# A change to a kernel

A Trainium2 kernel in raw Bass. Each change is traced through the code before it is run; then its result is given, and at the end why.

## The inputs

From the reference program:

~~~python
kernel_name = 'mk_seq_postln_d1_jaxref_r8_7f47a7'
~~~

The reference program's inputs, by name, type and shape:

~~~text
L0_attn_x_BSE: float32 [4, 1024, 128]
L0_attn_w_q: float32 [128, 16, 64]
L0_attn_w_k: float32 [128, 16, 64]
L0_attn_w_v: float32 [128, 16, 64]
L0_attn_w_o: float32 [128, 16, 64]
L0_ffn_W_exp: float32 [128, 512]
L0_ffn_b_exp: float32 [512]
L0_ffn_up_weights: float32 [9, 256, 2, 2]
L0_ffn_up_bias: float32 [512]
L0_ffn_down_weights: float32 [9, 256, 2, 2]
L0_ffn_W_con: float32 [512, 128]
L0_ffn_b_con: float32 [128]
L0_ffn_down_bias: float32 [128]
~~~

## The kernel

This version passes the check below. Parts that the changes do not touch are left out, as marked.

~~~python
from contextlib import ExitStack
import concourse.bass as bass
from concourse import mybir
from concourse.alu_op_type import AluOpType as ALU
ACT = mybir.ActivationFunctionType
F32 = mybir.dt.float32
F32R = mybir.dt.float32r
AX_X = mybir.AxisListType.X
P = 128
B, S, D = 4, 1024, 128
H, K = 16, 64
PAIRS = H // 2
UNITS = B * PAIRS
TILES = S // P
CH = 512
CHUNKS = S // CH
TPC = CH // P
# ... lines 18 to 25 stand in the diff
NS = len(STEPS)
START = [max(0, kt * P - qc * CH) for qc, kt in STEPS]
DIAG = [kt >= TPC * qc for qc, kt in STEPS]
ND = sum(DIAG)
ADDS = [kt > 0 for _, kt in STEPS]
NA = sum(ADDS)
LAG = 2
PRING = 3
# ... lines 34 to 39 left out
MAXES = [("max", ((h, 0, 0), (h, 1, 0))) for h in range(2)]
MAXES += [("max", ((h, qt, 0),)) for qt in range(2, TPC) for h in range(2)]
CHUNK0_MAXES = len(MAXES)
MAXES += [("max", ((0, TPC, 1), (1, TPC, 1)))]
MAXES += [("max", ((h, qt, part),)) for qt in range(TPC, TILES) for part in range(2) for h in range(2)
# ... lines 45 to 61 stand in the diff
NWORK = 4
NF = sum(map(len, FILL))
PREFETCH = [(f, 1) for f in EARLY] + [(f, 1) for fs in FILL for f in fs if f[0] != "norm" and f not in EARLY]
PREFETCH += [(f, 2) for f in EARLY]
OUT_TILES = (2, 2, 2, 2)
assert sum(OUT_TILES) == TILES and all(TPC % n == 0 for n in OUT_TILES) and len(OUT_TILES) == NWORK and NF % NWORK == 0
PER_BATCH = PAIRS * NF + NWORK
NSC = 2
assert 2 * NS % NSC == 0
class At:
    def __init__(self, c, cb=0, cj=0, b=None, j=None):
        self.c, self.cb, self.cj, self.b, self.j = c, cb, cj, b, j
    def __add__(self, n):
        return At(self.c + n, self.cb, self.cj, self.b, self.j)
    def times(self, n):
        return At(self.c * n, self.cb * n, self.cj * n, self.b, self.j)
    def bank(self):
        assert self.cb % NWORK == 0 and self.cj % NWORK == 0
        return self.c % NWORK
    def uses(self):
        return At(self.c // NWORK, self.cb // NWORK, self.cj // NWORK, self.b, self.j)
    def value(self):
        v = 0
        if self.b is not None and self.cb:
            v = self.b * self.cb
        if self.j is not None and self.cj:
            v = self.j * self.cj + v
# ... lines 89 to 101 stand in the diff
    ctx = ExitStack()
    with ctx:
        def sb(name, shape, dt=F32):
            return ctx.enter_context(nc.sbuf_tensor(name, shape, dt))
        def sem(name):
            return ctx.enter_context(nc.semaphore(name))
        X = sb("X", [P, B * TILES, D])
        XTH = sb("XTH", [P, B * S], F32R)
        XTL = sb("XTL", [P, B * S], F32R)
        WQKV = sb("WQKV", [P, 3, H * K])
        WOT = sb("WOT", [P, PAIRS, D])
        OT = sb("OT", [P, PAIRS, S])
# ... lines 114 to 117 left out
        PR = sb("PR", [P, PRING, 2, CH])
        SUM = sb("SUM", [P, CHUNKS, 2, CH])
        VP = sb("VP", [P, 2, TILES, 2 * K])
        VT = sb("VT", [P, CHUNKS, CH])
        WST = sb("WST", [P, 2, 3, P], F32R)
        CMASK = sb("CMASK", [P, CH])
        IDN = sb("IDN", [P, P])
        ONES = sb("ONES", [P, K])
        R0 = sb("R0", [P, CH])
        R = sb("R", [P, CH])
# ... lines 128 to 130 left out
        MV = sb("MV", [P, B * TILES, 2])
        MVT = sb("MVT", [P, TPC, 2])
        BS = sb("BS", [P, TPC, 6])
        RSTD = sb("RSTD", [P, B * TILES])
        HALF = sb("HALF", [P, B * TILES])
        W1 = sb("W1", [P, HID])
# ... lines 137 to 157 stand in the diff
        O = [ctx.enter_context(nc.psum_tensor(f"O{i}", [P, CH], F32)) for i in range(2)]
# ... lines 159 to 165 stand in the diff
        idn_set = sem("idn_set")
        pool_passed, dve_passed = sem("pool_passed"), sem("dve_passed")
        pool_self, dve_self = sem("pool_self"), sem("dve_self")
        laid_made, laid_copied, xt_hi = sem("laid_made"), sem("laid_copied"), sem("xt_hi")
        half_set, eps_added = sem("half_set"), sem("eps_added")
        brow_made, rstd_made, w2_made, w2_copied = sem("brow_made"), sem("rstd_made"), sem("w2_made"), sem("w2_copied")
        weights_hi, weights_lo = sem("weights_hi"), sem("weights_lo")
        work_ready = sem("work_ready")
        work_free = [sem(f"work_free{i}") for i in range(NWORK)]
        qk_hi = sem("qk_hi")
        dup_landed = [sem("dup_landed0"), sem("dup_landed1")]
        ln_made, recip_made, inverse_made = sem("ln_made"), sem("recip_made"), sem("inverse_made")
        negm_made, nrow_made, m_landed = sem("negm_made"), sem("nrow_made"), sem("m_landed")
        scores_ready, exp_done, mask_done = sem("scores_ready"), sem("exp_done"), sem("mask_done")
        pv_done, add_done, o_free = sem("pv_done"), sem("add_done"), sem("o_free")
        h1_added, stats_made = sem("h1_added"), sem("stats_made")
        aggregated = sem("aggregated")
        x1_made, x1t_made, x1t_copied = sem("x1_made"), sem("x1t_made"), sem("x1t_copied")
        hid_ready, gelu_done, y_ready, h2_made = sem("hid_ready"), sem("gelu_done"), sem("y_ready"), sem("h2_made")
# ... lines 185 to 206 stand in the diff
            return made
        def tokens_of(b, j, par, ahead):
            if j is None:
# ... lines 210 to 220 left out
        def prob(s, n=None):
            qc, kt = STEPS[s]
            n = CH - START[s] if n is None else n
            return SUM[:, qc, :, 0:n] if kt == 0 else PR[:, s % PRING, :, 0:n]
        block = ctx.enter_context(nc.Block())
        @block.sync
        def _(sp):
# ... lines 228 to 243 stand in the diff
                    cols = slice(c * CH, (c + 1) * CH)
                    sp.wait_ge(qk_hi, (f_unit.times(2 * CHUNKS) + (2 * c + 1)).value())
                    for h, src, dst in ((0, A, Bh), (1, Bh, A)):
                        sp.dma_start(QH[dst, par, h, cols].bitcast(F32), QH[src, par, h, cols].bitcast(F32))\
                            .then_inc(dup_landed[c], 16)
                    sp.wait_ge(qk_hi, (f_unit.times(2 * CHUNKS) + (2 * c + 2)).value())
                    for h, half in ((0, A), (1, Bh)):
                        sp.dma_start(KH1[half, par, h, cols].bitcast(F32), KHL[half, par, h, cols].bitcast(F32))\
                            .then_inc(dup_landed[c], 16)
            def rows(par, f_unit):
                sp.wait_ge(nrow_made, (f_unit + 1).value())
                for h in range(2):
                    row = K if h == 0 else 0
# ... lines 257 to 288 stand in the diff
                             X[:, g * TPC:(g + 1) * TPC, :]).then_inc(out_stored, 16)
            sp.wait_ge(out_stored, 16 * B * CHUNKS)
        @block.gpsimd
        def _(pool):
            nc.gpsimd.memset(IDN[:], 0.0).then_inc(pool_self, 1)
            nc.gpsimd.memset(CMASK[:], 0.0).then_inc(pool_self, 1)
            pool.wait_ge(pool_self, 1)
# ... lines 296 to 298 left out
            nc.gpsimd.affine_select(out=CMASK[:, CH - P:], in_=CMASK[:, CH - P:], compare_op=ALU.is_ge, fill=LOWEST,
                                    base=0, pattern=[[-1, P]], channel_multiplier=1).then_inc(consts_set, 1)
# ... lines 301 to 304 left out
            pool.wait_ge(ones_rows_set, 1)
            nc.gpsimd.memset(KH1[0:K, :, 1, :].bitcast(F32), 1.0).then_inc(ones_rows_set, 1)
            pool.wait_ge(ones_rows_set, 2)
# ... lines 308 to 318 stand in the diff
            nc.gpsimd.tensor_tensor(BROW[:, :], BROW[:, :], up_b_row, ALU.add).then_inc(brow_made, 1)
            fill = nc.gpsimd.to_reg(0.0)
            def mask(unit, s):
                if not DIAG[s]:
                    return
                pool.wait_ge(exp_done, (unit.times(2 * NS) + (2 * s + 2 + EXP_CREDIT)).value())
                pool.sem_inc(pool_passed, 1)
# ... lines 326 to 328 left out
            def add(unit, s):
# ... lines 330 to 334 left out
                else:
                    pool.wait_ge(exp_done, (unit.times(2 * NS) + (2 * s + 2 + EXP_CREDIT)).value())
                pool.wait_ge(pv_done, (unit.times(NS) + (FIRST_OF[qc] + 1 + PV_CREDIT)).value())
# ... lines 338 to 356 stand in the diff
                nc.gpsimd.tensor_scalar(rs, MV[:, lo:hi, 1], EPS, None, ALU.add).then_inc(eps_added, 1)
                deviations[0] += 1
                pool.wait_ge(eps_added, deviations[0])
                nc.gpsimd.tensor_tensor(rs, rs, HALF[:, 0:hi - lo], ALU.pow).then_inc(rstd_made, 1)
            pool.wait_ge(pv_done, NS * UNITS + PV_CREDIT)
            for n in range(POOL_STAGES):
# ... lines 363 to 378 stand in the diff
                deviation(g * TPC, (g + 1) * TPC)
        @block.tensor
        def _(pe):
            def lay(n):
                what, g = LAY[n]
                if what == "x":
                    pe.wait_ge(in_x[g >= CHUNKS], 16)
                    tiles = [X[:, g * TPC + i, :] for i in range(TPC)]
                elif what == "wo":
                    pe.wait_ge(in_wo, 16)
                    tiles = [wo_nat[:, (g * TPC + i) * P:(g * TPC + i + 1) * P] for i in range(TPC)]
                else:
                    pe.wait_ge(in_con, 16)
                    tiles = [wcon_nat[:, i, :] for i in range(HT)]
                if n >= 4:
                    pe.wait_ge(laid_copied, n - 3)
                for i, tile in enumerate(tiles):
                    t = nc.tensor.transpose(lay_banks[n % 4][:, i * P:(i + 1) * P], tile, IDN[:])
                t.then_inc(laid_made, 1)
# ... lines 398 to 404 left out
            def evacuated(at):
                pe.wait_ge(work_free[at.bank()], (at.uses() + 1).value())
# ... lines 407 to 442 left out
            def norm(f, w, unit):
# ... lines 444 to 448 left out
            def scores(unit, par, s, between):
                qc, kt = STEPS[s]
                q0, n = qc * CH + START[s], CH - START[s]
                for h in range(2):
                    use = 2 * s + h
                    dst = SC[use % NSC][:, 0:n]
                    pe.wait_ge(exp_done, (unit.times(2 * NS) + (use + 1)).value())
                    nc.tensor.matmul(dst, KHL[:, par, h, kt * P:(kt + 1) * P], QH[:, par, h, q0:q0 + n],
                                     start=True, stop=False)
                    if s == 0 and h == 0:
                        pe.wait_ge(m_landed, ((unit + 1).times(32)).value())
                    nc.tensor.matmul(dst, KH1[:, par, h, kt * P:(kt + 1) * P], QL[:, par, h, q0:q0 + n],
                                     start=False, stop=True).then_inc(scores_ready, 1)
                    if h == 0:
                        between()
            def pv(unit, par, s):
                qc, kt = STEPS[s]
                n = CH - START[s]
                if kt == 0:
                    pe.wait_ge(o_free, (unit.times(CHUNKS) + (qc + 1)).value())
                if DIAG[s]:
                    pe.wait_ge(mask_done, (unit.times(ND) + diags_until(s + 1)).value())
                else:
                    pe.wait_ge(exp_done, (unit.times(2 * NS) + (2 * s + 2 + EXP_CREDIT)).value())
                p = prob(s)
                for h in range(2):
# ... lines 475 to 483 stand in the diff
                    def fill(k):
                        for f, n, ahead in mine[:k]:
                            filler(f, base + n, unit + (ahead - 1), (par + ahead) % 2, tokens_of(b, j, par, ahead), numbers)
                        del mine[:k]
                    scores(unit, par, s, lambda: fill(1))
# ... lines 489 to 495 stand in the diff
                unit = At(PAIRS - 1, PAIRS, 0, b)
                for s in range(NS - LAG, NS):
                    pv(unit, 1, s)
                at = flush_base(b)
                tile = 0
                for n, tiles in enumerate(OUT_TILES):
                    if n == 1:
                        norm(("norm", 1, 0), take_work(at), unit)
                        at = at + 1
                    pe.wait_ge(o_free, At((PAIRS - 1) * CHUNKS + tile // TPC + 1 + O_CREDIT, PAIRS * CHUNKS, 0, b).value())
                    w = take_work(at)
                    for i in range(tiles):
                        tok = (tile + i) * P
                        for pr in range(PAIRS):
                            t = nc.tensor.matmul(w[:, i * P:(i + 1) * P], OT[:, pr, tok:tok + P], WOT[:, pr, :],
                                                 start=pr == 0, stop=pr == PAIRS - 1)
                    t.then_inc(work_ready, 1)
                    tile += tiles
                    at = at + 1
# ... lines 515 to 522 stand in the diff
            for i in range(HT):
                t = nc.tensor.matmul(lay_banks[len(LAY) % 4][:, i:i + 1], BROW[:, i * P:(i + 1) * P], ONES[0:1, 0:1],
                                     start=True, stop=True)
# ... lines 526 to 538 stand in the diff
                    if i == 0 and g >= 2:
                        pe.wait_ge(x1t_copied, g - 1)
                    t = nc.tensor.transpose(O[g % 2][:, i * P:(i + 1) * P], X[:, g * TPC + i, :], IDN[:])
                t.then_inc(x1t_made, 1)
            def up(g):
                pe.wait_ge(x1t_copied, g + 1)
                for t_ in range(HT):
                    if g > 0:
                        pe.wait_ge(gelu_done, (g - 1) * HT + t_ + 1)
                    nc.tensor.matmul(hid_banks[t_], W1[:, t_ * P:(t_ + 1) * P], x1T[g % 2], start=True,
                                     stop=True).then_inc(hid_ready, 1)
            def down(g):
                pe.wait_ge(gelu_done, (g + 1) * HT)
                if g >= 2:
                    pe.wait_ge(h2_made, g - 1)
                for i in range(TPC):
                    for t_ in range(HT):
# ... lines 556 to 564 stand in the diff
                    transpose_x1(g + 2)
                if g == DOWN_LAG:
                    pe.wait_ge(down_done, 3 * STAGES)
                    for i in range(HT):
                        t = nc.tensor.transpose(WORK[1][:, i * P:(i + 1) * P], w2t[:, i * P:(i + 1) * P], IDN[:])
# ... lines 570 to 576 left out
        def _(act):
            def hi(dst, src):
                return nc.scalar.activation(dst, src, ACT.Copy)
            def stage_weights(col):
                w = hi(WST[:, 0, :, :], WQKV[:, :, bass.ds(col, P)])
                w.then_inc(weights_hi, 1)
            nc.scalar.preload_act_table_set("natural_log_exp_and_others")
            def lay(n):
                act.wait_ge(laid_made, n + 1)
                hi(XTH[:, n * CH:(n + 1) * CH], lay_banks[n % 4]).then_inc(xt_hi, 1)
# ... lines 587 to 590 left out
            def evacuate(f, at, unit, nxt):
# ... lines 592 to 610 left out
                elif f[0] == "norm":
                    _, qc, back = f
# ... lines 613 to 617 left out
                    nc.scalar.activation(R0[:, :], R0[:, :], ACT.Exp, scale=-1.0).then_inc(recip_made, 1)
            def exp(unit, s, h):
                qc, kt = STEPS[s]
                n, use = CH - START[s], 2 * s + h
                act.wait_ge(scores_ready, (unit.times(2 * NS) + (use + 1)).value())
                if h == 0 and kt == 0:
                    act.wait_ge(o_free, (unit.times(CHUNKS) + (qc + 1)).value())
                elif h == 0:
                    act.wait_ge(pv_done, (unit.times(NS) + (s + 1 - PRING + PV_CREDIT)).value())
# ... lines 627 to 641 stand in the diff
                    if not mine:
                        exp(unit, s, 1)
# ... lines 644 to 661 stand in the diff
                    if t_ == 0 and g > DOWN_LAG:
                        act.wait_ge(y_ready, g - DOWN_LAG)
                    nc.scalar.activation(G[g % (DOWN_LAG + 1)][:, t_, :], hid_banks[t_], ACT.Gelu,
                                         bias=BIAS1[:, t_:t_ + 1]).then_inc(gelu_done, 1)
        @block.vector
        def _(dve):
            links = [0]
            def link(op):
                links[0] += 1
                op.then_inc(dve_self, 1)
                dve.wait_ge(dve_self, links[0])
# ... lines 673 to 677 left out
            def lay(n):
                what, g = LAY[n]
                bank = lay_banks[n % 4]
                if what == "x":
                    dve.wait_ge(xt_hi, n + 1)
                    op = lo(XTL[:, g * CH:(g + 1) * CH], bank, XTH[:, g * CH:(g + 1) * CH])
                else:
                    dve.wait_ge(laid_made, n + 1)
                    if what == "wo":
                        op = nc.vector.tensor_scalar(WOT[:, g * TPC:(g + 1) * TPC, :],
                                                     bank.rearrange("p (t d) -> p t d", t=TPC), -1.0, None, ALU.mult)
                    else:
                        op = nc.vector.tensor_copy(w2t, bank)
                op.then_inc(laid_copied, 1)
            def compose_up(n):
# ... lines 693 to 703 stand in the diff
            def stage_low(col, staged):
                dve.wait_ge(weights_hi, staged.value())
                lo(WST[:, 1, :, :], WQKV[:, :, bass.ds(col, P)], WST[:, 0, :, :]).then_inc(weights_lo, 1)
            stage_low(0, At(1))
            for cr, n in ((exp_done, EXP_CREDIT), (pv_done, PV_CREDIT), (o_free, O_CREDIT)):
                dve.sem_inc(cr, n)
            def consume(f, at, unit, nxt, pair=None):
                w = WORK[at.bank()]
                free = work_free[at.bank()]
                if f[0] == "proj" and f[1] < 2:
                    _, n, c = f
                    done = {(0, 0): 1, (1, 0): 2, (0, 1): 3, (1, 1): 4}[(n, c)]
# ... lines 716 to 752 left out
                elif f[0] == "norm":
                    _, qc, back = f
                    norms = (unit + -back).times(CHUNKS) + qc
                    dve.wait_ge(recip_made, (norms + 1).value())
                    nc.vector.tensor_tensor(R[:, :], w[:, :], R0[:, :], ALU.mult).then_inc(free, 1)
                    dve.wait_ge(free, (at.uses() + 1).value())
                    nc.vector.scalar_tensor_tensor(R[:, :], R[:, :], 2.0, R0[:, :], ALU.subtract,
                                                   ALU.mult).then_inc(inverse_made, 1)
# ... lines 761 to 801 stand in the diff
                for n, tiles in enumerate(OUT_TILES):
# ... lines 803 to 808 stand in the diff
                    nc.vector.tensor_tensor(xs, w, xs, ALU.add).then_inc(work_free[at.bank()], 1)
                    dve.wait_ge(work_free[at.bank()], (at.uses() + 1).value())
                    dve.sem_inc(dve_passed, 1)
# ... lines 812 to 814 left out
                    dve.wait_ge(h1_added, b * TILES + (first + tiles))
                    dve.sem_inc(dve_passed, 1)
                    for i in range(tiles):
                        nc.vector.bn_aggr(MVT[:, i, :], BS[:, i, :]).then_inc(aggregated, 1)
                    dve.wait_ge(aggregated, b * TILES + (first + tiles))
                    nc.vector.tensor_copy(MV[:, bass.ds(b * TILES + first, tiles), :], MVT[:, 0:tiles, :])\
# ... lines 821 to 830 stand in the diff
                nc.vector.tensor_tensor(xs, WORK[g % 2][:, :].rearrange("p (t d) -> p t d", t=TPC), xs,
                                        ALU.add).then_inc(h2_made, 1)
                dve.wait_ge(h2_made, g + 1)
                for i in range(TPC):
                    nc.vector.bn_stats(BS[:, i, :], X[:, g * TPC + i, :]).then_inc(h1_added, 1)
# ... lines 836 to 872 stand in the diff
                if g >= DOWN_LAG:
                    residual(g - DOWN_LAG)
# ... lines 875 to 895 left out
    for i, (shape, dtype) in enumerate(_OUTS):
# ... lines 897 to 902 left out
~~~

## The check

Each version is built for the chip and then run in the instruction-level simulator with its race detector on. The run must end, and the outputs must be finite and agree with the reference within bounds. A version can fail by a data race, a semaphore race, a deadlock, NaN or inf, wrong values, a read of memory that it has not written, or a refusal by the build. The simulator fills memory that was never written with NaN and refuses most reads of bytes that still belong to an earlier tile.

## Change 1, to the kernel above

~~~diff
--- before.py
+++ after.py
@@ -18,8 +18,10 @@
 HID = 512
 HT = HID // P
 STAGES = 9
+BLOCK_STAGES = 7
+AHEAD = 3
 DOWN_LAG = 2
-POOL_STAGES = 5
+POOL_STAGES = 4
 EPS = 1e-5
 LOWEST = -3.0e38
 STEPS = [(qc, kt) for qc in range(CHUNKS) for kt in range(TPC * (qc + 1))]
@@ -45,17 +47,17 @@
           if (qt, part) != (TPC, 1)]
 FILL = [[] for _ in range(NS)]
 FILL[0] = [("proj", 1, 0), ("proj", 0, 1)]
-FILL[1] = [("proj", 1, 1), ("proj", 2, 1)]
-FILL[2] = [("vt", 0), ("norm", 1, 1), ("vt", 1)] + MAXES[0:2]
-FILL[3] = MAXES[2:6]
-FILL[4] = MAXES[6:9]
-FILL[5] = MAXES[9:12] + [("norm", 0, 0)]
-FILL[6] = MAXES[12:16]
-FILL[7] = MAXES[16:19]
-FILL[8] = MAXES[19:21]
+FILL[1] = [("proj", 1, 1), ("proj", 2, 1), ("norm", 1, 1), ("vt", 0)]
+FILL[2] = [("vt", 1)] + MAXES[0:4]
+FILL[3] = MAXES[4:7]
+FILL[4] = MAXES[7:10]
+FILL[5] = MAXES[10:13] + [("norm", 0, 0)]
+FILL[6] = MAXES[13:17]
+FILL[7] = MAXES[17:18]
+FILL[8] = MAXES[18:21]
 FILL[9] = [("mt",)]
-FILL[10] = [("proj", 0, 0)]
-FILL[11] = [("proj", 2, 0)]
+FILL[10] = [("proj", 2, 0), ("proj", 0, 0)]
+FILL[11] = []
 EARLY = [("proj", 0, 0), ("proj", 2, 0)]
 LAST_PROJ = [f for fs in FILL for f in fs if f[0] == "proj" and f not in EARLY][-1]
 assert sum(f[0] == "max" for fs in FILL for f in fs) == len(MAXES)
@@ -89,13 +91,13 @@
         v = v + self.c
         return v
 def butterfly_op(eng, y, scratch, w, stage, rows, part):
-    s = 2 ** stage
+    s, width = 2 ** stage, y.shape[-1]
     pairs = y.rearrange("p (n i s) -> p n s i", i=2, s=s)
     w = w.rearrange("p (n s o i) -> p n s o i", s=s, o=2, i=2)
-    sides = [scratch[:, i * HID:(i + 1) * HID].rearrange("p (n s o) -> p n s o", s=s, o=2) for i in range(2)]
+    sides = [scratch[:, i * width:(i + 1) * width].rearrange("p (n s o) -> p n s o", s=s, o=2) for i in range(2)]
     if part == 2:
         return eng.tensor_tensor(pairs, sides[0], sides[1], ALU.add)
-    src = pairs[:, :, :, part:part + 1].broadcast_to([y.shape[0], HID // 2 // s, s, 2])
+    src = pairs[:, :, :, part:part + 1].broadcast_to([y.shape[0], width // 2 // s, s, 2])
     wt = w[:, :, :, :, part] if rows else w[:, :, :, part, :]
     return eng.tensor_tensor(sides[part], src, wt, ALU.mult)
 def post_norm_layer(nc, x, w_q, w_k, w_v, w_o, W_exp, b_exp, up_w, up_b, down_w, W_con, b_con, down_b, out):
@@ -137,21 +139,27 @@
         W2 = sb("W2", [P, HT, D])
         BC = sb("BC", [P, D])
         BIAS1 = sb("BIAS1", [P, HT])
-        stage_w = [OT[:, i, :] for i in range(PAIRS)] + [VP[:, 1].rearrange("p t k -> p (t k)")]
+        inner_w = [OT[0:HT, st // 4, st % 4 * 2 * P:(st % 4 + 1) * 2 * P] for st in range(BLOCK_STAGES)]
+        outer_w = [OT[0:1, 2 + i, :] for i in range(STAGES - BLOCK_STAGES)]
+        BLOCKS = R[0:HT, 0:P]
         w_raw = PR[:, :, :, :].rearrange("p a h c -> p (a h c)")
         wo_nat = w_raw[:, 0:1024]
         wcon_nat = w_raw[:, 1024:1536].rearrange("p (t d) -> p t d", t=HT)
         up_b_row = w_raw[0:1, 2048:2048 + HID]
         fly = SUM[:, :, :, :].rearrange("p a h c -> p (a h c)")
-        up_scratch, row_scratch = fly[:, 0:2 * HID], fly[0:1, 2 * HID:4 * HID]
+        block_scratch, row_scratch = fly[0:HT, 0:2 * P], fly[0:1, 0:2 * HID]
         down_row = w_raw[:, 2560:2560 + D]
-        BROW = R[0:1, :]
-        late_w = [WQKV[:, i, :] for i in range(3)] + [VP[:, i].rearrange("p t k -> p (t k)") for i in range(2)]
-        late_w += [PR[:, i].rearrange("p h c -> p (h c)") for i in range(3)] + [WQKV[:, 0, :]]
+        BROW = R0[0:1, :]
+        late = [WQKV[:, i, :] for i in range(3)] + [VT[:, :, :].rearrange("p c n -> p (c n)")]
+        up_w_slot = [late[n % 4] for n in range(STAGES)]
+        up_scratch = VP[:, 0].rearrange("p t k -> p (t k)")
+        down_w_slot = [VP[:, 1].rearrange("p t k -> p (t k)")] + [PR[:, i].rearrange("p h c -> p (h c)") for i in range(PRING)]
+        down_w_slot += late + [up_scratch]
+        assert len(down_w_slot) == STAGES
         down_scratch = SUM[:, 0].rearrange("p h c -> p (h c)")
         w2t = W2[:, :, :].rearrange("p t d -> p (t d)")
         ot_flat = OT[:, :, :].rearrange("p a s -> p (a s)")
-        x1T = [ot_flat[:, i * CH:(i + 1) * CH] for i in range(2)]
+        x1T = [CMASK[:, :], SUM[:, 1, 0, :]]
         G = [ot_flat[:, (2 + HT * i) * CH:(2 + HT * i + HT) * CH].rearrange("p (t c) -> p t c", t=HT)
              for i in range(DOWN_LAG + 1)]
         SC = [ctx.enter_context(nc.psum_tensor(f"SC{i}", [P, CH], F32)) for i in range(NSC)]
@@ -159,7 +167,8 @@
         WORK = [ctx.enter_context(nc.psum_tensor(f"WORK{i}", [P, CH], F32)) for i in range(NWORK)]
         in_x, in_w = [sem("in_x0"), sem("in_x1")], sem("in_w")
         in_exp, in_wo, in_con, in_b, in_bc = sem("in_exp"), sem("in_wo"), sem("in_con"), sem("in_b"), sem("in_bc")
-        stage_in = [sem(f"stage_in{i}") for i in range(STAGES)]
+        in_rows, blocks_done, brow_in = sem("in_rows"), sem("blocks_done"), sem("brow_in")
+        up_in, down_in = [[sem(f"{w}_in{i}") for i in range(STAGES)] for w in ("up", "down")]
         up_done, down_done = sem("up_done"), sem("down_done")
         consts_set = sem("consts_set")
         rows_set, ones_rows_set, bc_made = sem("rows_set"), sem("ones_rows_set"), sem("bc_made")
@@ -185,22 +194,45 @@
         out_made, out_stored = sem("out_made"), sem("out_stored")
         EXP_CREDIT, PV_CREDIT, ADD_CREDIT, O_CREDIT = NSC, PRING, PRING, 2
         LAY = [("x", g) for g in range(B * CHUNKS)] + [("wo", g) for g in range(CHUNKS)] + [("con", 0)]
+        def lays_after(n):
+            return [CHUNKS + (n - 8) // 2] if n >= 8 and n % 2 == 0 and CHUNKS + (n - 8) // 2 < len(LAY) else []
+        assert CHUNKS + (len(PREFETCH) - 9) // 2 >= len(LAY)
         lay_banks = [SC[0][:, :], SC[1][:, :], O[0][:, :], O[1][:, :]]
         hid_banks = [SC[0][:, :], SC[1][:, :], WORK[2][:, :], WORK[3][:, :]]
         x_tiles = x.rearrange("b (t p) d -> p (b t) d", p=P)
         out_tiles = out.rearrange("b (t p) d -> p (b t) d", p=P)
         def unit_at(b, j, par):
             return At(par, PAIRS, 2, b, j)
-        def work_base(b, j, par):
-            first = j is None and par == 0
-            return At(len(PREFETCH) + NF * par - (not first), PER_BATCH, 2 * NF, b, j)
+        FIRST, MIDDLE, PENULTIMATE, LAST = range(4)
+        def sweep(eng, window, flush):
+            with eng.Fori(0, B - 1) as b:
+                window(b, None, 0, FIRST)
+                window(b, None, 1, MIDDLE)
+                with eng.Fori(1, PAIRS // 2) as j:
+                    window(b, j, 0, MIDDLE)
+                    window(b, j, 1, MIDDLE)
+                flush(b)
+            window(B - 1, None, 0, FIRST)
+            window(B - 1, None, 1, MIDDLE)
+            with eng.Fori(1, PAIRS // 2 - 1) as j:
+                window(B - 1, j, 0, MIDDLE)
+                window(B - 1, j, 1, MIDDLE)
+            window(B - 1, PAIRS // 2 - 1, 0, PENULTIMATE)
+            window(B - 1, PAIRS // 2 - 1, 1, LAST)
+            flush(B - 1)
+        def work_base(b, j, par, kind):
+            return At(len(PREFETCH) + NF * par - (kind != FIRST) - (len(EARLY) if kind == LAST else 0),
+                      PER_BATCH, 2 * NF, b, j)
         def flush_base(b):
-            return At(len(PREFETCH) + PAIRS * NF - 1, PER_BATCH, 0, b)
-        def fillers(first):
+            left_out = sum(NF - len(fillers(kind)) for kind in (PENULTIMATE, LAST)) if isinstance(b, int) and b == B - 1 else 0
+            return At(len(PREFETCH) + PAIRS * NF - 1 - left_out, PER_BATCH, 0, b)
+        def fillers(kind):
             n, made = 0, []
             for s, fs in enumerate(FILL):
                 for f in fs:
-                    if first and f == ("norm", 1, 1):
+                    if kind == FIRST and f == ("norm", 1, 1):
+                        continue
+                    if (kind == PENULTIMATE and f in EARLY) or (kind == LAST and f[0] != "norm"):
                         continue
                     made.append((s, f, n, 1 + (f in EARLY)))
                     n += 1
@@ -228,16 +260,19 @@
             sp.dma_start(X[:, 0:TILES, :], x_tiles[:, 0:TILES, :]).then_inc(in_x[0], 16)
             for n, w in enumerate((w_q, w_k, w_v)):
                 sp.dma_start(WQKV[:, n, :], w.rearrange("e h k -> e (h k)")).then_inc(in_w, 16)
-            sp.dma_start(R[0:1, :], b_exp.rearrange("(a n) -> a n", a=1)).then_inc(in_b, 16)
+            sp.dma_start(BLOCKS, b_exp.rearrange("(a n) -> a n", a=HT)).then_inc(in_b, 16)
             sp.dma_start(up_b_row, up_b.rearrange("(a n) -> a n", a=1)).then_inc(in_b, 16)
             sp.dma_start(W1[:, :], W_exp).then_inc(in_exp, 16)
             def stage_weights(w, st, dst, done):
                 src = w[st:st + 1].rearrange("a k i o -> a (k i o)").broadcast_to([P, 2 * HID])
                 sp.dma_start(dst, src).then_inc(done, 16)
-            def bulk(stages):
-                for st in stages:
-                    stage_weights(up_w, st, stage_w[st], stage_in[st])
-            bulk(range(0, 3))
+            for st in range(STAGES):
+                w = up_w[st:st + 1].rearrange("s k i o -> s (k i o)")
+                if st < BLOCK_STAGES:
+                    sp.dma_start(inner_w[st], w.rearrange("s (a n) -> (s a) n", a=HT)).then_inc(in_rows, 16)
+                else:
+                    sp.dma_start(outer_w[st - BLOCK_STAGES], w).then_inc(in_rows, 16)
+            sp.dma_start(X[:, TILES:, :], x_tiles[:, TILES:, :]).then_inc(in_x[1], 16)
             def copies(par, f_unit):
                 A, Bh = slice(0, K), slice(K, P)
                 for c in range(CHUNKS):
@@ -257,32 +292,33 @@
                     dst = QL[row:row + 1, par, h, :].rearrange("a (t c) -> a t c", t=TILES)
                     sp.dma_start(dst.bitcast(F32), NROW[h * TILES:(h + 1) * TILES, :].bitcast(F32)).then_inc(m_landed, 16)
             copies(0, At(0))
-            bulk(range(3, STAGES))
-            sp.dma_start(X[:, TILES:, :], x_tiles[:, TILES:, :]).then_inc(in_x[1], 16)
+            sp.wait_ge(blocks_done, 1)
+            sp.dma_start(BROW, BLOCKS).then_inc(brow_in, 16)
             sp.dma_start(wo_nat, w_o.rearrange("e h k -> e (h k)")).then_inc(in_wo, 16)
             sp.dma_start(wcon_nat, W_con.rearrange("(t p) d -> p t d", p=P)).then_inc(in_con, 16)
             sp.dma_start(BC[:, :], b_con.rearrange("(a n) -> a n", a=1).broadcast_to([P, D])).then_inc(in_bc, 16)
             sp.dma_start(down_row, down_b.rearrange("(a n) -> a n", a=1).broadcast_to([P, D])).then_inc(in_bc, 16)
             rows(0, At(0))
-            with sp.Fori(0, B) as b:
-                for par in range(2):
-                    copies(1 - par, unit_at(b, None, par) + 1)
-                    rows(1 - par, unit_at(b, None, par) + 1)
-                with sp.Fori(1, PAIRS // 2) as j:
-                    for par in range(2):
-                        copies(1 - par, unit_at(b, j, par) + 1)
-                        rows(1 - par, unit_at(b, j, par) + 1)
-            sp.wait_ge(m_landed, 32 * (UNITS + 1))
+            def window(b, j, par, kind):
+                if kind != LAST:
+                    unit = unit_at(b, j, par) + 1
+                    copies(1 - par, unit)
+                    rows(1 - par, unit)
+            sweep(sp, window, lambda b: None)
+            sp.wait_ge(m_landed, 32 * UNITS)
             for c in range(CHUNKS):
-                sp.wait_ge(dup_landed[c], 64 * (UNITS + 1))
-            sp.wait_ge(weights_lo, UNITS + 2)
+                sp.wait_ge(dup_landed[c], 64 * UNITS)
+            sp.wait_ge(weights_lo, UNITS)
             for n in range(STAGES):
-                if n == 3:
-                    sp.wait_ge(pv_done, NS * UNITS + PV_CREDIT)
-                    sp.wait_ge(add_done, NA * UNITS + ADD_CREDIT)
-                if n == STAGES - 1:
-                    sp.wait_ge(down_done, 3)
-                stage_weights(down_w, STAGES - 1 - n, late_w[n], stage_in[n])
+                if n >= 4:
+                    sp.wait_ge(up_done, 3 * (n - 3))
+                stage_weights(up_w, n, up_w_slot[n], up_in[n])
+            sp.wait_ge(pv_done, NS * UNITS + PV_CREDIT)
+            sp.wait_ge(add_done, NA * UNITS + ADD_CREDIT)
+            for n in range(STAGES):
+                if n == 1 + PRING:
+                    sp.wait_ge(up_done, 3 * STAGES)
+                stage_weights(down_w, STAGES - 1 - n, down_w_slot[n], down_in[n])
             for g in range(B * CHUNKS):
                 sp.wait_ge(out_made, (g + 1) * TPC)
                 sp.dma_start(out_tiles[:, g * TPC:(g + 1) * TPC, :],
@@ -308,11 +344,15 @@
             pool.sem_inc(add_done, ADD_CREDIT)
             pool_n = 2
             pool.wait_ge(in_b, 32)
+            pool.wait_ge(in_rows, 16 * STAGES)
             for st in range(STAGES):
-                pool.wait_ge(stage_in[st], 16)
+                y, scratch, w = (BLOCKS, block_scratch, inner_w[st]) if st < BLOCK_STAGES else \
+                    (BROW, row_scratch, outer_w[st - BLOCK_STAGES])
+                if st == BLOCK_STAGES:
+                    pool.sem_inc(blocks_done, 1)
+                    pool.wait_ge(brow_in, 16)
                 for part in range(3):
-                    butterfly_op(nc.gpsimd, BROW[:, :], row_scratch, stage_w[st][0:1], st, True, part)\
-                        .then_inc(pool_self, 1)
+                    butterfly_op(nc.gpsimd, y, scratch, w, st, True, part).then_inc(pool_self, 1)
                     pool_n += 1
                     if part > 0:
                         pool.wait_ge(pool_self, pool_n)
@@ -338,19 +378,14 @@
                 pool.wait_ge(add_done, (unit.times(NA) + (adds_until(s) + ADD_CREDIT)).value())
                 total = SUM[:, qc, :, START[s]:]
                 nc.gpsimd.tensor_tensor(total, total, prob(s), ALU.add).then_inc(add_done, 1)
-            def window(b, j, par, first):
+            def window(b, j, par, kind):
                 unit = unit_at(b, j, par)
                 for s in range(NS):
                     mask(unit, s)
                     if s > 0:
                         add(unit, s - 1)
                 add(unit, NS - 1)
-            with pool.Fori(0, B) as b:
-                for par in range(2):
-                    window(b, None, par, par == 0)
-                with pool.Fori(1, PAIRS // 2) as j:
-                    for par in range(2):
-                        window(b, j, par, False)
+            sweep(pool, window, lambda b: None)
             deviations = [0]
             def deviation(lo, hi):
                 rs = RSTD[:, lo:hi]
@@ -363,16 +398,15 @@
                 if n == 0:
                     pool.wait_ge(half_set, 1)
                     pool.wait_ge(stats_made, (B - 1) * TILES)
-                    deviation(0, (B - 1) * TILES)
-                if n == POOL_STAGES - 1:
-                    pool.wait_ge(stats_made, B * TILES)
-                    deviation((B - 1) * TILES, B * TILES)
-                pool.wait_ge(stage_in[n], 32)
+                    deviation(0, AHEAD * TPC)
+                pool.wait_ge(down_in[n], 16)
                 for part in range(3):
-                    butterfly_op(nc.gpsimd, w2t, down_scratch, late_w[n], STAGES - 1 - n, False, part)\
+                    butterfly_op(nc.gpsimd, w2t, down_scratch, down_w_slot[n], STAGES - 1 - n, False, part)\
                         .then_inc(down_done, 1)
                     if part > 0:
                         pool.wait_ge(down_done, 3 * n + part + 1)
+            pool.wait_ge(stats_made, B * TILES)
+            deviation(AHEAD * TPC, B * TILES)
             for g in range(B * CHUNKS):
                 pool.wait_ge(x1_made, (g + 1) * TPC)
                 pool.wait_ge(stats_made, (B * CHUNKS + g + 1) * TPC)
@@ -475,9 +509,9 @@
                     t = nc.tensor.matmul(O[qc][h * K:(h + 1) * K, START[s]:], VP[:, par, kt, h * K:(h + 1) * K],
                                          p[:, h, :], start=kt == 0, stop=s == LAST_OF[qc])
                 t.then_inc(pv_done, 1)
-            def window(b, j, par, first):
-                unit, base = unit_at(b, j, par), work_base(b, j, par)
-                queue = fillers(first)
+            def window(b, j, par, kind):
+                unit, base = unit_at(b, j, par), work_base(b, j, par, kind)
+                queue = fillers(kind)
                 numbers = {f: base + n for _, f, n, _ in queue}
                 for s in range(NS):
                     mine = [(f, n, ahead) for at, f, n, ahead in queue if at == s]
@@ -489,7 +523,7 @@
                     fill(1)
                     if s >= LAG:
                         pv(unit, par, s - LAG)
-                    elif not first:
+                    elif kind != FIRST:
                         pv(unit + -1, 1 - par, NS + s - LAG)
                     fill(len(mine))
             def flush(b):
@@ -515,8 +549,8 @@
             pe.wait_ge(laid_copied, CHUNKS)
             for n, (f, ahead) in enumerate(PREFETCH):
                 filler(f, At(n), At(ahead - 2), ahead - 1, 0, {g: At(m) for m, (g, a) in enumerate(PREFETCH) if a == 1})
-            for n in range(CHUNKS, len(LAY)):
-                lay(n)
+                for job in lays_after(n):
+                    lay(job)
             pe.wait_ge(consts_set, 2)
             pe.wait_ge(brow_made, 1)
             pe.wait_ge(laid_copied, len(LAY) - 3)
@@ -526,13 +560,7 @@
             t.then_inc(laid_made, 1)
             pe.wait_ge(ones_rows_set, 2)
             pe.wait_ge(laid_copied, len(LAY) + 1)
-            with pe.Fori(0, B) as b:
-                for par in range(2):
-                    window(b, None, par, par == 0)
-                with pe.Fori(1, PAIRS // 2) as j:
-                    for par in range(2):
-                        window(b, j, par, False)
-                flush(b)
+            sweep(pe, window, flush)
             def transpose_x1(g):
                 for i in range(TPC):
                     pe.wait_ge(x1_made, g * TPC + i + 1)
@@ -556,9 +584,11 @@
                         t = nc.tensor.matmul(WORK[g % 2][:, i * P:(i + 1) * P], G[g % (DOWN_LAG + 1)][:, t_, i * P:(i + 1) * P],
                                              W2[:, t_, :], start=t_ == 0, stop=t_ == HT - 1)
                 t.then_inc(y_ready, 1)
-            pe.wait_ge(stats_made, B * TILES)
+            pe.wait_ge(o_free, CHUNKS * UNITS + O_CREDIT)
             transpose_x1(0)
             transpose_x1(1)
+            for n in range(1, NWORK + 1):
+                evacuated(flush_base(B - 1) + n)
             for g in range(B * CHUNKS):
                 up(g)
                 if g + 2 < B * CHUNKS:
@@ -627,15 +657,15 @@
                     act.wait_ge(add_done, (unit.times(NA) + (adds_until(s + 1 - PRING) + ADD_CREDIT)).value())
                 nc.scalar.activation(prob(s)[:, h, :], SC[use % NSC][:, 0:n], ACT.Exp,
                                      scale=K ** -0.5).then_inc(exp_done, 1)
-            def window(b, j, par, first):
-                unit, base = unit_at(b, j, par), work_base(b, j, par)
-                queue = fillers(first)
+            def window(b, j, par, kind):
+                unit, base = unit_at(b, j, par), work_base(b, j, par, kind)
+                queue = fillers(kind)
                 for s in range(NS):
                     exp(unit, s, 0)
                     mine = [(f, n, ahead) for at, f, n, ahead in queue if at == s]
                     for i, (f, n, ahead) in enumerate(mine):
                         evacuate(f, base + n, unit, (par + ahead) % 2)
-                        if f == LAST_PROJ:
+                        if f == LAST_PROJ and kind in (FIRST, MIDDLE):
                             stage_weights(pair_col(j, par, 2))
                         if i == 0:
                             exp(unit, s, 1)
@@ -644,18 +674,14 @@
             act.wait_ge(rows_set, 1)
             for n, (f, ahead) in enumerate(PREFETCH):
                 evacuate(f, At(n), At(-1), ahead - 1)
+                for job in lays_after(n):
+                    if LAY[job][0] == "x":
+                        lay(job)
                 if f == LAST_PROJ:
                     stage_weights(P)
-            for n in range(CHUNKS, B * CHUNKS):
-                lay(n)
-            with act.Fori(0, B) as b:
-                for par in range(2):
-                    window(b, None, par, par == 0)
-                with act.Fori(1, PAIRS // 2) as j:
-                    for par in range(2):
-                        window(b, j, par, False)
-                evacuate(("norm", 1, 0), flush_base(b) + 1,
-                         At(PAIRS - 1, PAIRS, 0, b), 0)
+            def flush(b):
+                evacuate(("norm", 1, 0), flush_base(b) + 1, At(PAIRS - 1, PAIRS, 0, b), 0)
+            sweep(act, window, flush)
             for g in range(B * CHUNKS):
                 for t_ in range(HT):
                     act.wait_ge(hid_ready, g * HT + t_ + 1)
@@ -693,11 +719,12 @@
                 st, part = n // 3, n % 3
                 if n == 0:
                     dve.wait_ge(in_exp, 16)
+                    dve.wait_ge(pv_done, NS * (UNITS - 1) + PV_CREDIT)
                 if part == 0:
-                    dve.wait_ge(stage_in[st], 16)
+                    dve.wait_ge(up_in[st], 16)
                 if n > 0 and part != 1:
                     dve.wait_ge(up_done, n)
-                butterfly_op(nc.vector, W1[:, :], up_scratch, stage_w[st], st, True, part).then_inc(up_done, 1)
+                butterfly_op(nc.vector, W1[:, :], up_scratch, up_w_slot[st], st, True, part).then_inc(up_done, 1)
             for n in range(CHUNKS):
                 lay(n)
             dve.wait_ge(in_w, 48)
@@ -761,41 +788,43 @@
                     dve.wait_ge(inverse_made, (norms + 1).value())
                     dst = OT[:, bass.ds(pair, 1), qc * CH:(qc + 1) * CH].rearrange("p a c -> p (a c)")
                     nc.vector.tensor_tensor(dst, O[qc][:, :], R[:, :], ALU.mult).then_inc(o_free, 1)
-            def window(b, j, par, first):
-                unit, base = unit_at(b, j, par), work_base(b, j, par)
+            def window(b, j, par, kind):
+                unit, base = unit_at(b, j, par), work_base(b, j, par, kind)
                 mine = par if j is None else j * 2 + par
-                queue = fillers(first)
+                queue = fillers(kind)
                 for i in reversed(range(len(queue) - 1)):
-                    if queue[i][1][0] == "norm":
+                    if queue[i][1][0] == "norm" and queue[i + 1][1][0] != "norm":
                         queue[i], queue[i + 1] = queue[i + 1], queue[i]
                 for s, f, n, ahead in queue:
                     back = f[2] if f[0] == "norm" else 0
                     consume(f, base + n, unit + (ahead - 1), (par + ahead) % 2, pair=mine - back)
-                    if f == MAXES[0]:
+                    if kind == LAST:
+                        for step in range(0, 12) if back else range(12, 3 * STAGES):
+                            compose_up(step)
+                    if f == MAXES[0] and kind in (FIRST, MIDDLE):
                         stage_low(pair_col(j, par, 2), unit + 3)
             dve.wait_ge(consts_set, 1)
-            composed = 0
             for n, (f, ahead) in enumerate(PREFETCH):
                 consume(f, At(n), At(ahead - 2), ahead - 1)
+                for job in lays_after(n):
+                    lay(job)
                 if f == LAST_PROJ:
                     stage_low(P, At(2))
-                if n >= 4 and composed < 3 * STAGES:
-                    compose_up(composed)
-                    composed += 1
-            for n in range(composed, 3 * STAGES):
-                compose_up(n)
-            for n in range(CHUNKS, len(LAY)):
-                lay(n)
             dve.wait_ge(in_bc, 32)
             nc.vector.tensor_tensor(BC[:, :], BC[:, :], down_row, ALU.add).then_inc(bc_made, 1)
             dve.wait_ge(laid_made, len(LAY) + 1)
             nc.vector.tensor_copy(BIAS1[:, :], lay_banks[len(LAY) % 4][:, 0:HT]).then_inc(laid_copied, 1)
-            with dve.Fori(0, B) as b:
-                for par in range(2):
-                    window(b, None, par, par == 0)
-                with dve.Fori(1, PAIRS // 2) as j:
-                    for par in range(2):
-                        window(b, j, par, False)
+            def normalise(g, done):
+                for t in range(g * TPC, (g + 1) * TPC):
+                    nc.vector.tensor_scalar(X[:, t, :], X[:, t, :], MV[:, t, 0:1], RSTD[:, t:t + 1],
+                                            ALU.subtract, ALU.mult).then_inc(done, 1)
+            def copy_x1t(g):
+                dve.wait_ge(x1t_made, g + 1)
+                nc.vector.tensor_copy(x1T[g % 2], O[g % 2][:, :]).then_inc(x1t_copied, 1)
+                xs = X[:, g * TPC:(g + 1) * TPC, :]
+                bc = BC[:, :].rearrange("p (a d) -> p a d", a=1).broadcast_to([P, TPC, D])
+                link(nc.vector.tensor_tensor(xs, xs, bc, ALU.add))
+            def flush(b):
                 at = flush_base(b)
                 unit = At(PAIRS - 1, PAIRS, 0, b)
                 first = 0
@@ -803,6 +832,10 @@
                     if n == 1:
                         consume(("norm", 1, 0), at, unit, 0, pair=PAIRS - 1)
                         at = at + 1
+                    if n == 2 and isinstance(b, int) and b == B - 1:
+                        dve.wait_ge(rstd_made, 1)
+                        for g in range(AHEAD):
+                            normalise(g, x1_made)
                     dve.wait_ge(work_ready, (at + 1).value())
                     xs = X[:, bass.ds(b * TILES + first, tiles), :]
                     w = WORK[at.bank()][:, 0:tiles * P].rearrange("p (t d) -> p t d", t=tiles)
@@ -821,10 +854,7 @@
                         .then_inc(stats_made, tiles)
                     first += tiles
                     at = at + 1
-            def normalise(g, done):
-                for t in range(g * TPC, (g + 1) * TPC):
-                    nc.vector.tensor_scalar(X[:, t, :], X[:, t, :], MV[:, t, 0:1], RSTD[:, t:t + 1],
-                                            ALU.subtract, ALU.mult).then_inc(done, 1)
+            sweep(dve, window, flush)
             def residual(g):
                 dve.wait_ge(y_ready, g + 1)
                 xs = X[:, g * TPC:(g + 1) * TPC, :]
@@ -836,37 +866,29 @@
                 dve.wait_ge(h1_added, (B * CHUNKS + g + 1) * TPC)
                 for i in range(TPC):
                     nc.vector.bn_aggr(MV[:, g * TPC + i, :], BS[:, i, :]).then_inc(stats_made, 1)
-            def copy_x1t(g):
-                dve.wait_ge(x1t_made, g + 1)
-                nc.vector.tensor_copy(x1T[g % 2], O[g % 2][:, :]).then_inc(x1t_copied, 1)
-                xs = X[:, g * TPC:(g + 1) * TPC, :]
-                bc = BC[:, :].rearrange("p (a d) -> p a d", a=1).broadcast_to([P, TPC, D])
-                link(nc.vector.tensor_tensor(xs, xs, bc, ALU.add))
             def result(g):
                 dve.wait_ge(rstd_made, 2 + g + 1)
                 normalise(g, out_made)
-            dve.wait_ge(rstd_made, 2)
             dve.wait_ge(bc_made, 1)
             def compose_down(stages):
                 for n in stages:
-                    dve.wait_ge(stage_in[n], 32)
+                    dve.wait_ge(down_in[n], 16)
                     for part in range(3):
                         if part != 1:
                             dve.wait_ge(down_done, 3 * n + part)
-                        butterfly_op(nc.vector, w2t, down_scratch, late_w[n], STAGES - 1 - n, False, part)\
+                        butterfly_op(nc.vector, w2t, down_scratch, down_w_slot[n], STAGES - 1 - n, False, part)\
                             .then_inc(down_done, 1)
-            for g in range(3):
-                normalise(g, x1_made)
             for g in range(2):
                 copy_x1t(g)
-            compose_down(range(POOL_STAGES, POOL_STAGES + 3))
+            compose_down(range(POOL_STAGES, POOL_STAGES + 2))
             for g in range(B * CHUNKS):
                 if g + 2 < B * CHUNKS:
                     copy_x1t(g + 2)
-                if g + 3 < B * CHUNKS:
-                    normalise(g + 3, x1_made)
+                if g + AHEAD < B * CHUNKS:
+                    dve.wait_ge(rstd_made, 2)
+                    normalise(g + AHEAD, x1_made)
                 if g == 0:
-                    compose_down(range(POOL_STAGES + 3, STAGES))
+                    compose_down(range(POOL_STAGES + 2, STAGES))
                 if g == DOWN_LAG:
                     dve.wait_ge(w2_made, 1)
                     nc.vector.tensor_copy(w2t, WORK[1][:, :]).then_inc(w2_copied, 1)
~~~

### Trace

1. The hunks, in order.
 - Constants: `BLOCK_STAGES = 7`, `AHEAD = 3`, `POOL_STAGES` 5 to 4.
 - `FILL`: `norm 1,1` and `vt 0` move to step 1. `proj 2,0` now precedes `proj 0,0` at step 10, and step 11 is empty.
 - `butterfly_op`: width comes from `y`.
 - Overlays: inner/outer weights in OT, BLOCKS in R, BROW in R0, up weights in WQKV and VT, scratch in VP[:,0], down weights in VP, PR, WQKV and VT, x1T in CMASK and SUM[:,1,0].
 - Semaphores: `in_rows`, `blocks_done`, `brow_in`, `up_in`, `down_in`.
 - `sweep` and four kinds peel the last batch; `work_base` and `flush_base` follow.
 - SP: row weights, BLOCKS to BROW, fewer copies, new tail loads. Pool: seven stages on blocks, two deviations.
 - PE, ACT and DVE: `lays_after`, `compose_up` in LAST, early `normalise`, weaker waits before `transpose_x1`.

2. Counts. MAXES holds 2+4+1+14 = 21, and the slices 0:4, 4:7, 7:10, 10:13, 13:17, 17:18, 18:21 cover it. NF = 6+2+2+21+1 = 32, a multiple of 4. PREFETCH has 2+28+2 = 32 entries. PER_BATCH = 260, which matches 255 window items plus 5 in the flush.

3. Work numbers in the last batch. PENULTIMATE drops two EARLY items and makes 30. LAST starts at c = 32+32-1-2 = 61 against PENULTIMATE's 31, so they differ by exactly 30. LAST keeps two norms. `left_out` = 2+30 = 32, so the flush c is 32+256-1-32 = 255; LAST's c of 61 plus 6*32 for j = 3 is 253, and two items give 255. The numbers are contiguous and `bank()` sees multiples of 4. Integer b and j go through `value()` as plain products.

4. Weights staging. Two stagings precede the sweep and one follows in each of UNITS-2 windows, so `sp.wait_ge(weights_lo, UNITS)` is reachable. The last real staging, in window 29, serves unit 31. SP makes `rows` once before and 31 times inside, giving 32*UNITS; dup gives 4*16 per unit and chunk, the awaited 64*UNITS.

5. Does proj(2,0) before proj(0,0) read WST too early? The filler lines that wait for `weights_lo` are left out. The printed `stage_low` runs right after MAXES[0] in step 2, and PE takes work numbers at step 10 whose bank reuse needs DVE consumes made after it. `qk_hi` counts only n<2 projections, whose order 00, 10, 01, 11 is kept. Nothing printed breaks here.

6. Step 1 of a window. PE issues scores with `proj 1,1`, then `proj 2,1`, then `pv(unit + -1, ..., NS-1)`, then norm and `vt 0`. VP[1-par] is thus last read by a matmul ahead of the vt transpose; matmuls complete in order. The norm needs the previous unit's last add, which Pool issues at the end of its previous window, without a wait on anything later. DVE swaps norm with vt; it has no work of its own for vt, so the swap forms no cycle. Exp of qc=0 waits for the norm at step 5 of the previous unit, qc=1 for the norm at step 1: both earlier.

7. LAST on DVE: the queue is two norms. The guard `queue[i + 1][1][0] != "norm"` keeps them in order. Steps 0..11 follow the first, 12..26 the second. Every step occurs once.

8. Up-weight slots. WQKV is free after `weights_lo` 32, whose lo reads follow the ACT hi reads. VT is last read by vt of unit 31; `m_landed` 32*32 comes after mt of that unit, later on PE. For n=4, `up_done >= 3` means stage 0 has left slot 0; for n=8, `up_done >= 15` covers stage 4. DVE step 12 needs `up_in[4]`, whose wait is already met by step 2. Scratch VP[:,0] held unit 30's values: `dve.wait_ge(pv_done, NS * (UNITS - 1) + PV_CREDIT)` closes that, and unit 31 uses VP[:,1].

9. Down-weight slots. VP1 and PR0..2 are loaded after all pv and adds. Slots 4..8 wait for `up_done` 27, which also frees VP0. Pool stages 0..3 end at `down_done` 12; DVE stage 4 waits for 12. Stages 4,5 then 6..8 reach 27, the PE wait at g = 2. SUM[:,0] as scratch is free since PE issued norm(0,0) before the last pv that Pool waits for.

10. Bias row. Each block has 128 values and 256 weights; for s=64, n=1, s*o*i = 256. Stages 7 and 8 see 512 and 1024. `pool.wait_ge(in_rows, 16 * STAGES)` awaits all nine loads, so completion order is immaterial. `blocks_done` is raised after the wait on part 2, and `brow_in` guards R0. Scratch fly[0:4,0:256] and fly[0:1,0:1024] overlap, but every stage ends with a wait. Is `sp.dma_start(BROW, BLOCKS)` legal with [1,512] against [4,128]? The passing NROW DMA pairs [1,8,128] with [8,128], so strict shape equality is not demanded. Both hold 512 elements, BROW is contiguous in one partition and BLOCKS steps partitions only through dim 0, as the Trainium skill requires of SBUF-side patterns. The builder's matching rule is not printed; a small doubt stays.

11. Lays. Jobs 2..10 come after n = 8..24. All three engines use the same places; ACT skips the non-x jobs. PE lay(8) at n=20 waits for `in_wo`, which SP sends after copies(0), whose four q/k projections are n = 0, 2, 3, 4, and after `blocks_done`, which PE does not feed. The bias product in bank 3 follows copy 8, the one of lay 7.

12. Tail. Pool's first deviation covers tiles 0..11 after `stats_made` 24; DVE asks for `rstd_made` 1 in the last flush before group 2. Pool needs only pv_done, not that group. Normalised tiles 0..11 are disjoint from batch 3's 24..31. PE's `o_free` wait covers both O banks: DVE does the last norm at n==1.

13. `hid_banks` use WORK2/3 and `down` WORK0/1. The flush takes numbers +0..+4; `evacuated` on +1..+4 covers the last use of every bank. SC was read before the exp_done that the final pv awaited. With this the dropped `stats_made` wait is replaced.

14. x1T: SUM[:,1,0] was last read by norm(1,0), ahead of the transposes on PE, and copy_x1t waits for those. CMASK's readers are in omitted lines, but belong to finished windows. G starts at slot 2 of OT, written only after `hid_ready`, past the output product. At g=0 copy_x1t(2) has x1_made 12; `normalise(3)` then waits for `rstd_made` 2, given after `stats_made` 32. PE's transpose(3) comes after up(1), DVE's copy at g=1. No circular wait arises. `out` waits 2+g+1 still match two deviations.

15. Weighing. No fault is established. The riskiest new accesses are up scratch in VP[:,0], closed by the `pv_done` wait, and PE's early write of the WORK banks, closed by the four `evacuated` calls. What remains is the reshaping DMA and the omitted filler waits. The forecast is that the version passes.

Verdict before the run: it passes the check (chance of passing: 80 in 100).

### Result

The version failed with a data race.

~~~text
PsumBankConflict: PSUM bank conflict (core 0): DVE READ(O1) and the earlier PE WRITE(O1) both use PSUM bank 3, partitions 0-31, and nothing orders them: the earlier instruction is PE instruction #4235 and engine DVE is only synchronized with PE instructions through #4232.
Prior Instruction I-4392 :  PE Matmult wait:S[mask_done]>=248 out=[dt.float32@O1_set+384:[[512, 64], [1, 128]]] in=[dt.float32@PR_set+2048:[[3072, 128], [1, 128]], dt.float32@VP_set+896:[[2048, 128], [1, 64]]] start_tensor_calc=False stop_tensor_calc=True tile_size=(128, 64) tile_position=(0, 0) 
Current Instruction I-8440 : DVE TensorTensor wait:S[inverse_made]>=62 out=[dt.float32@OT_set+6656:[[8192, 128], [1, 512]]] in=[dt.float32@O1_set:[[512, 128], [1, 512]], dt.float32@R_set:[[512, 128], [1, 512]]] op=AluOpType.mult  update:S[o_free]++1
~~~

## Trying a fix

The current line is DVE's `norm 1,1` of unit 30: 62 = 30*2 + 1 + 1, reading O1. The prior line is that unit's `pv` step 11, whose `mask_done` is 31*8 = 248, at column 384. PE issues it at step 1 of unit 31. Full windows put two `proj` items before it and the norm behind it. The new LAST filter drops both, so `lambda: fill(1)` issues the norm first, and the chain `work_ready`, `recip_made`, `inverse_made` (partly in omitted lines) likely covers PE only up to that product. At step 5, `norm 0,0` likewise precedes `pv` step 3. One repair is to put both norms behind their `pv`. Holding back LAST's two early fills does that on PE without changing work numbers or adding semaphore waits.

~~~diff
--- before.py
+++ after.py
@@ -520,6 +520,7 @@
                             filler(f, base + n, unit + (ahead - 1), (par + ahead) % 2, tokens_of(b, j, par, ahead), numbers)
                         del mine[:k]
-                    scores(unit, par, s, lambda: fill(1))
-                    fill(1)
+                    early = 0 if kind == LAST else 1
+                    scores(unit, par, s, lambda: fill(early))
+                    fill(early)
                     if s >= LAG:
                         pv(unit, par, s - LAG)
~~~

In LAST both norms now fall to `fill(len(mine))`, behind `pv` 11 of unit 30 and `pv` 3 of unit 31, so their `work_ready` covers those writes. ACT holds `exp(unit, s, 1)` until it evacuates the norm, but neither that `pv` nor the norm needs this exp, and scores for h = 1 need only the previous step's. No cycle appears. The overlays of the tail and the reshaping DMA remain the main risk. Chance of passing: 82 in 100.

The patched version passed the check.

The run confirms that with both norms behind their `pv` in LAST the detector finds no ordering fault and the outputs agree; it was not run on a chip. The patch cures the fault. It only moves those two norm products later in PE's queue, and keeps every part of the change. The step 5 norm was moved in the same edit, so no run tested it alone.

## Why change 1 failed

The deciding rule comes from the message and from the Trainium skill's PSUM page: accesses by two engines to one PSUM bank and quadrant must be ordered, and a semaphore chain orders a reader only after the producer's instructions up to the one that carries the increment. In LAST, DVE reads `O[qc]` after waits on the norm chain alone, so there the place of the norm product in PE's queue is the only protection.

Before the change every window that kept `norm 1,1` issued it at step 2, after the step 1 `pv`. `norm 0,0` stood last at step 5, behind the two items that the `fill(1)` calls took.

A chip is exposed too. If the accesses overlap, that page gives a collision error and wrong reads. If DVE reads first, the last contribution is missing.

The trace in hindsight. Step 6 went wrong. "PE issues scores with `proj 1,1`, then `proj 2,1`, then `pv(unit + -1, ..., NS-1)`, then norm and `vt 0`" is the MIDDLE order, taken as valid for every kind. Step 7 reached the LAST queue, "two norms", but ran it only on DVE. Running PE's `mine` list for LAST at s = 1 and s = 5 would have shown the first `fill(1)` consuming each norm before its `pv`. The message names only the O1 case; the patched version covers O0 as well.

Step 12's "Pool needs only pv_done" is loose: `half_set` and `stats_made` are also awaited, as that step partly says. Step 13 names the wrong wait: the final `pv` is on a diagonal step and awaits `mask_done`; it is Pool's `mask` that waits for `exp_done`. The doubts of step 15, the reshaping DMA and the filler waits, were not where the failure lay.

To carry over. When a peeled window drops items from a queue whose order is set by position (`fill(1)`, `fill(1)`, then pv, then the rest), rerun the producer's queue for each kind and check that the consumer's semaphore chain still starts after the last write to the PSUM bank.
